# A change to a kernel

A Trainium2 kernel in raw Bass. Each change is traced through the code before it is run; then its result is given, and at the end why.

## The inputs

From the reference program:

~~~python
kernel_name = 'mk_xattn_ffn_d1_seqx_r8_f3c8b1'
~~~

The reference program's inputs, by name, type and shape:

~~~text
x: float32 [64, 64, 256]
ctx_2048: float32 [64, 64, 256]
L0_xattn_Wq: float32 [64, 64]
L0_xattn_bq: float32 [64]
L0_xattn_Wk: float32 [64, 64]
L0_xattn_bk: float32 [64]
L0_xattn_Wv: float32 [64, 64]
L0_xattn_bv: float32 [64]
L0_xattn_Wo: float32 [64, 64]
L0_xattn_bo: float32 [64]
L0_ffn_Wr: float32 [16, 256]
L0_ffn_bias: float32 [16]
L0_ffn_Wg: float32 [16, 256, 128]
L0_ffn_Wu: float32 [16, 256, 128]
L0_ffn_Wd: float32 [16, 128, 256]
L0_ffn_sWg: float32 [256, 128]
L0_ffn_sWu: float32 [256, 128]
L0_ffn_sWd: float32 [128, 256]
~~~

## The kernel

This version passes the check below. Parts that the changes do not touch are left out, as marked.

~~~python
import itertools
from contextlib import ExitStack
import concourse.bass as bass
from concourse import mybir
ALU = mybir.AluOpType
ACT = mybir.ActivationFunctionType
AX = mybir.AxisListType
F32 = mybir.dt.float32
BF16 = mybir.dt.bfloat16
I32 = mybir.dt.int32
class Step:
    def __init__(self, r, i=None, turn=4):
        self.r, self.i, self.turn = r, i, turn
    def batch(self, off=0):
        return self.r + off if self.i is None else self.turn * self.i + (self.r + off)
    def pair(self, off=0):
        h = (self.r + off) // 2
        return h if self.i is None else self.turn // 2 * self.i + h
    def mod(self, n, off=0):
        return (self.r + off) % n
    def odd_pair(self, off=0):
        return (self.r + off) // 2 % 2
    def value(self, per_batch, add):
        v = per_batch * self.r + add
        return v if self.i is None else (self.turn * per_batch) * self.i + v
    def pairs(self, off, per=1, add=0):
        v = per * ((self.r + off) // 2) + add
        return v if self.i is None else (self.turn // 2 * per) * self.i + v
    def turns(self, off, n, per, add=0):
        v = per * ((self.r + off) // n) + add
        return v if self.i is None else (self.turn // n * per) * self.i + v
    def has(self, off, n=64):
        return self.i is not None or 0 <= self.r + off < n
def wait(eng, sem, value, most=None):
    if isinstance(value, int):
        if most is not None:
            value = min(value, most)
        if value <= 0:
            return
    eng.wait_ge(sem, value)
def xattn_moe(nc, x, ctx_in, w6, bias6, rope, ident_in, w_router, b_router, w_gu, w_down,
              shared_gu, shared_down, counts, below, out):
    NB, C, T = 64, 64, 256
    P = 128
    H, D = 8, 8
    ORDER = (0, 2, 4, 6, 1, 3, 5, 7)
    NP = NB // 2
    PARTS = 3
    KR = PARTS * PARTS * D
    MROW = 96
    SCALE = float(D) ** -0.5
    EPS = 1e-5
    E, I = 16, 128
    TT = NP
# ... lines 55 to 75 left out
    def slots_for(g):
        return (2 * P * first_of(g + 1) + E * (P - 1)) // P
    LATE_COPY = 28
    PLACED = [(8 * g + 17, 6) for g in range(6)] + [(62, 6), (66, 1), (69, 2)]
# ... lines 80 to 86 stand in the diff
        def psum(name):
            return stack.enter_context(nc.psum_tensor(name, [P, 512], F32))
        def sem(name):
            return stack.enter_context(nc.semaphore(name))
# ... lines 91 to 98 stand in the diff
        ident_b = sb("ident_b", [P, P], BF16)
        eps = sb("eps", [P, 1])
        st1 = sb("st1", [P, 2, 6])
        mv1 = sb("mv1", [P, NP, 2])
        std1 = sb("std1", [P, NP])
        rstd1 = sb("rstd1", [P, NP])
        shift1 = sb("shift1", [P, NP])
        xn = sb("xn", [P, 2, T])
        work = sb("work", [P, 4, 2, T])
        rc, rs, qk, rest = [work[:, i] for i in range(4)]
        parts_sb = sb("parts_sb", [P, 2 * 2 * PARTS * T], BF16)
        parts = parts_sb[:].rearrange("p (n s k t) -> p n s k t", n=2, s=2, k=PARTS)
        QK = sb("QK", [P, 8, H, T], BF16)
        Q = [QK[:, i] for i in range(4)]
        K = [QK[:, 4 + i] for i in range(4)]
        M = sb("M", [P, 2, 2 * H])
        Mb = sb("Mb", [P, 2, 2, 2 * H], BF16)
        Mt = sb("Mt", [4 * H, 2, P], BF16)
        wide = sb("wide", [P, 8 * ROW])
        V = [wide[:, 1024 * i:1024 * i + 1024].rearrange("p (s b h e) -> p s b h e", s=2, b=2, h=H) for i in range(2)]
        Pr = [sb(f"Pr{i}", [P, 2 * T]) for i in range(H)]
        Vcols = [wide[:, 1024 * i:1024 * i + 1024] for i in range(2)]
        O = sb("O", [P, T])
        rden = sb("rden", [P, 16])
        On = [sb(f"On{i}", [P, 2, P]) for i in range(2)]
        OT = sb("OT", [P, T])
# ... lines 125 to 143 left out
        CU = sb("CU", [P, GROUPS + 1, W])
# ... lines 145 to 147 left out
        slot = sb("slot", [P, 2, TT], I32)
        small = sb("small", [P, 3, E])
        base, fill_at, ones = small[:, 0], small[:, 1].bitcast(I32), small[:, 2, 0:1]
# ... lines 151 to 166 left out
        ar = [OT[:, P * i:P * i + P] for i in range(2)]
# ... lines 168 to 172 left out
        bank_a = psum("bank_a")
        bank_b = psum("bank_b")
        tile_bank = (bank_a, bank_b)
        up_bank, mid_bank, down_bank = bank_st, (bank_o, bank_s[2]), bank_s[0:2]
        taken = [((n - 11) % 16 % 3, 1)[(n - 11) % 16 == 15] for n in range(2 * H)]
        S_BANK = (taken[:H], taken[H:])
        S_BACK = [[next(d for d in range(1, 9) if taken[H * m + k - d] == taken[H * m + k]) for k in range(H)]
                  for m in range(2)]
        s_x = [sem(f"s_xin{g}") for g in range(8)]
        s_w = sem("s_w")
# ... lines 183 to 188 stand in the diff
        s_ptw = [sem(f"s_ptw{i}") for i in range(4)]
        s_stk = [sem(f"s_stk{i}") for i in range(4)]
        s_mr = [sem(f"s_mr{i}") for i in range(2)]
# ... lines 192 to 194 left out
        s_rstd1 = sem("s_rstd1")
        s_rc1 = sem("s_rc1")
        s_xn = sem("s_xn")
# ... lines 198 to 203 stand in the diff
        s_p2 = sem("s_p2")
        s_pt = sem("s_pt")
        s_S = sem("s_S")
# ... lines 207 to 221 left out
        s_WO = sem("s_WO")
# ... lines 223 to 227 left out
        s_bo = sem("s_bo")
# ... lines 229 to 249 left out
        s_const = sem("s_const")
# ... lines 251 to 278 left out
        def steps(eng, step, first=FIRST, loop=LOOP, last=LAST, turn=4):
            for b in range(first, loop[0] if loop else last):
                step(Step(b, None, turn))
            if not loop:
                return
            with eng.Fori(loop[0] // turn, loop[1] // turn) as i:
                for r in range(turn):
                    step(Step(r, i, turn))
            for b in range(loop[1], last):
                step(Step(b, None, turn))
# ... lines 289 to 291 left out
        PAD = 64
        MINUS = -1.0058441162109375
        Qf, Kf = [q.bitcast(F32) for q in Q], [k.bitcast(F32) for k in K]
# ... lines 295 to 311 left out
        def fill_rows(half, engine):
            _, rows = nc.values_load_multi_w_load_instructions(
                fill_at[0:1, E // 2 * half:E // 2 * (half + 1)], engines=[engine], min_val=0, max_val=BLANK - P,
                skip_runtime_bounds_check_because="a region's first row and a count of at most 4096")
            return rows
        def apart(eng):
            eng.wait_ge(s_w, 48)
        block = stack.enter_context(nc.Block())
        @block.sync
        def _(sp):
            def load_x(g):
                sp.dma_start(X[:, 4 * g:4 * g + 4, :],
# ... lines 324 to 334 stand in the diff
                if not isinstance(index, int):
                    sp.compute_val(index)
                return index
            def load(dst, sems, at, off, pair):
                p = at.odd_pair(off)
                sp.dma_start(dst[:, p:p + 1, :].rearrange("p a t -> p (a t)"),
                             ctx_in.rearrange("(n p) t -> n p t", p=P)[bass.ds(pair, 1), :, :]
                             .rearrange("n p t -> (n p) t")).then_inc(sems[p], 16)
            def weights(n):
# ... lines 344 to 350 left out
                if n == 2:
                    sp.wait_ge(s_blank, 2)
                    sp.dma_start(slots[BLANK:BLANK + P, :], blank).then_inc(s_fill, 16)
# ... lines 354 to 360 stand in the diff
                sp.wait_ge(s_ST, H * NB)
                for e in range(0, E, 4):
                    for c in range(2):
                        sp.dma_start(wgu[:, e:e + 4, c, :],
                                     w_gu.rearrange("e (c p) i -> p e c i", p=P)[:, e:e + 4, c, :]).then_inc(s_gu, 16)
            def step(at):
                if at.i is None and at.r == -7:
                    for g in range(1, 8):
                        load_x(g)
                if at.i is None and 0 <= at.r < 4:
                    weights(at.r)
                if at.i is None and at.r == 60:
                    late_weights()
                if at.i is None and at.r == DRAIN:
                    expert_weights()
                if at.r % 2 == 0 and at.has(8):
                    pair = known(at.pair(8))
                    alone(s_proj, at.value(1, 6))
                    load(ctx_k, s_ck, at, 8, pair)
                if at.r % 2 == 0 and at.has(4):
                    pair = known(at.pair(4))
                    alone(s_vp, at.pairs(4, add=-1))
# ... lines 383 to 403 stand in the diff
                    alone(s_tme, at.value(1, 2))
                    c = at.mod(4, 1)
                    m = at.mod(2, 1)
                    sp.dma_start(Q[c][MROW:MROW + 2].rearrange("r h t -> r (h t)"), Mt[:, m, :]).then_inc(s_mr[m], 16)
                if at.has(5):
# ... lines 409 to 421 stand in the diff
                sp.dma_start(slots[bass.ds(row, P), :], blank).then_inc(s_fill, 16)
            def feed(at):
                if at.has(0, NS):
                    read = known(at.value(1, -7))
                    row = early[at.r] if at.i is None and at.r < 8 else nc.values_load(first_row[0:1, bass.ds(at.batch(), 1)], engines=[mybir.EngineType.SP],
# ... lines 427 to 429 left out
                    sp.dma_start(xg[:, at.mod(8), :], slots[bass.ds(row, P), :]).then_inc(s_xg[at.mod(8)], 16)
# ... lines 431 to 437 left out
            sp.wait_ge(s_PV, 2 * NB)
# ... lines 439 to 472 left out
                sp.wait_ge(s_o[i], 16 * ((GROUPS - i + 1) // 2))
        @block.gpsimd
        def _(pool):
            pieces = [(w[:], 0.0)]
            for i in range(2):
                pieces += [(V[i][:, :, :, :, 0:8], 0.0), (V[i][:, :, :, :, 9:32], 0.0), (V[i][:, :, :, :, 8:9], 1.0)]
            for n, (piece, fill) in enumerate(pieces):
                wait(pool, s_zero, n)
                nc.gpsimd.memset(piece, fill).then_inc(s_zero, 1)
            pool.wait_ge(s_zero, len(pieces))
            nc.gpsimd.memset(blank, 0.0).then_inc(s_blank, 1)
            pool.wait_ge(s_blank, 1)
            nc.gpsimd.iota(blank[:, T:T + 1].bitcast(mybir.dt.int32), pattern=[[0, 1]], base=2 * TT * P,
                           channel_multiplier=1).then_inc(s_blank, 1)
            pool.wait_ge(s_blank, 2)
# ... lines 488 to 493 stand in the diff
                if GROUP * g < LATE_COPY:
                    wait(pool, (s_second, s_first)[k], 16 * GROUP * (g - 2 if k == 0 else g + 1))
                else:
# ... lines 497 to 502 left out
            def scatter(g, k, first, end):
# ... lines 504 to 506 left out
                for n in range(first, end):
                    row = (n + GROUP * k if n >= LATE_COPY else n) % RING
                    pool.indirect_dma_start(
                        out=slots, out_offset=bass.IndirectOffsetOnAxis(ap=slot[:, k, n:n + 1], axis=0),
                        in_=ring[:, row, :], in_offset=None).then_inc((s_first, s_second)[k], 16)
            def step(at):
                if at.r % 2 == 0 and at.has(-4):
                    p = at.odd_pair(-4)
                    y, t = vv[:, p, 3:4], newton[:, 0:1]
                    if at.pair(-4) % GROUP == 0:
                        wait(pool, s_second, 16 * (at.pair(-4) - RING + GROUP))
# ... lines 518 to 520 left out
                    nc.gpsimd.tensor_tensor(t, mv2[:, p, 0:1], y, ALU.mult).then_inc(s_nw, 1)
                    wait(pool, s_nw, at.pairs(-4, 3, 2))
                    nc.gpsimd.tensor_tensor(vv[:, p, 0:1], newton[:, 2:3], t, ALU.subtract).then_inc(s_nw, 1)
# ... lines 524 to 528 left out
                if at.r in STORES and at.r < DRAIN:
                    nc.gpsimd.memset(stored, 0.0).then_inc(s_stored, 1)
                if at.has(6):
                    p, h = at.odd_pair(6), at.mod(2)
# ... lines 533 to 544 stand in the diff
                    wait(pool, s_TM, at.value(1, 1))
                    nc.gpsimd.tensor_tensor(Mb[:, c, 0, :], M[:, c, :], newton[:, 2:3].to_broadcast([P, 2 * H]),
                                            ALU.subtract).then_inc(s_hi, 1)
                    wait(pool, s_hi, at.value(1, 3))
                    nc.gpsimd.tensor_tensor(Mb[:, c, 1, :], M[:, c, :], Mb[:, c, 0, :],
# ... lines 550 to 556 stand in the diff
            for k in range(2):
                scatter(8, k, 30, 32)
            def put(at):
                if at.has(-4, NS):
                    wait(pool, s_ye, at.value(1, -3))
                    pool.indirect_dma_start(
                        out=results, out_offset=bass.IndirectOffsetOnAxis(
                            ap=ids_out[:, at.mod(8, -4):at.mod(8, -4) + 1], axis=0),
                        in_=ys[at.mod(8, -4)], in_offset=None,
                        bounds_check=2 * TT * P - 1, oob_is_err=False).then_inc(s_put[at.mod(8, -4)], 16)
# ... lines 567 to 572 stand in the diff
            def shared_silu(n):
                wait(act, s_sa, n - 1)
# ... lines 575 to 585 stand in the diff
                for k in range(H):
                    if at.has(0):
                        wait(act, s_ST, at.value(8, k + 1))
                        if k % 4 == 0:
                            wait(act, s_PV, at.value(2, -1 + k // 4))
                        nc.scalar.activation(Pr[k][:], bank_st[k % 2][:], ACT.Exp, scale=SCALE).then_inc(s_exp, 1)
                    if k == 1 and at.r % 2 == 0 and at.has(6):
                        p, pair = at.odd_pair(6), at.pair(6)
                        act.wait_ge(s_rstd1, 1 if at.i is None and pair < 4 else 2)
                        wait(act, s_proj, at.value(1, 3))
                        apart(act)
# ... lines 597 to 602 stand in the diff
                        wait(act, s_second, 16 * (at.pair(-4) // GROUP * GROUP - RING + GROUP))
                        apart(act)
                        nc.scalar.activation(ring[:, at.pair(-4) % RING, 0:T], X[:, bass.ds(at.pair(-4), 1), :].rearrange("p a t -> p (a t)"),
                                             ACT.Identity, scale=vv[:, p, 3:4], bias=vv[:, p, 0:1]).then_inc(s_xs, 1)
                    if k == 7 and at.r in (65, 66):
# ... lines 608 to 610 left out
                        nc.scalar.activation(ring[:, first + GROUP:first + GROUP + 2, 0:T],
                                             ring[:, first:first + 2, 0:T], ACT.Copy).then_inc(s_xc, 1)
                    if k == 2 and at.has(1):
                        m = at.mod(2, 1)
                        wait(act, s_TM, at.value(1, 2))
                        wait(act, s_mr[m], at.turns(1, 2, 16))
                        nc.scalar.activation(Mt[:, m, :], bank_a[:].bitcast(BF16)[0:4 * H, 0:P], ACT.Copy).then_inc(s_tme, 1)
                    if k == 2 and at.has(-1):
                        wait(act, s_PV, at.value(2, 0))
                        wait(act, s_T1, at.value(1, -1))
                        nc.scalar.activation(O[:], bank_o[:, 0:T], ACT.Copy).then_inc(s_Oe, 1)
                    if k == 0 and at.r % 2 == 1 and at.has(1):
                        wait(act, s_vp, at.pairs(1, add=1))
                        wait(act, s_PV, at.pairs(1, 4, -4))
                        nc.scalar.activation(
                            V[at.odd_pair(1)][:].rearrange("p s b h e -> p (s b h) e")[:, :, 0:D],
                            bank_a[:].rearrange("p (g e) -> p g e", e=D)[:, 0:32, :], ACT.Copy).then_inc(s_Ve, 1)
                    if k == 7 and at.r % 2 == 0 and at.has(-2):
                        wait(act, s_BT, at.pairs(-2, add=1))
                        wait(act, s_WO, at.pairs(-2))
                        nc.scalar.activation(OT[:], bank_b[:, 0:T], ACT.Copy).then_inc(s_BTe, 1)
                    if k == 0 and at.r % 2 == 0 and at.has(-6):
                        wait(act, s_xt, at.pairs(-6, add=1))
                        nc.scalar.activation(xT_all[:, at.pair(-6)], bank_b[:, 0:2 * P].rearrange("p (c n) -> p c n", c=2),
                                             ACT.Copy).then_inc(s_xte, 1)
# ... lines 636 to 641 left out
                    if (at.r, k) in ((69, 7), (70, 1)):
                        for row in fills[0:E // 4] if at.r == 69 else fills[E // 4:]:
                            act.dma_start(slots[bass.ds(row, P), :], blank).then_inc(s_fill, 16)
# ... lines 645 to 648 left out
            def tile(at, n, base):
                if at.has(0, n):
                    implied(act, at, s_g, at.value(1, base - 1))
                    wait(act, s_t, at.value(1, base + 1))
                    nc.scalar.activation(xTs[at.mod(2)][:], tile_bank[at.mod(2)][:, 0:2 * P]
                                         .rearrange("p (c n) -> p c n", c=2), ACT.Copy).then_inc(s_te, 1)
                if at.has(-3, n):
                    if at.i is None and at.r == 3:
# ... lines 657 to 659 left out
                    nc.scalar.activation(aT[at.mod(2, -3)][:, 0:P], mid_bank[at.mod(2, -3)][:, 0:P],
                                         ACT.Copy).then_inc(s_he, 1)
                if at.has(-1, n):
                    if at.i is None and at.r == 1:
# ... lines 664 to 666 left out
                    nc.scalar.activation(sg[:, at.mod(2, -1), 0:I], up_bank[at.mod(2, -1)][:, 0:I],
# ... lines 668 to 670 left out
            for n in range(EARLY, TT):
                shared_silu(n)
        @block.vector
        def _(dve):
# ... lines 675 to 681 stand in the diff
                    if p < end:
                        if p % 4 == 0 or p == first:
                            dve.wait_ge(s_x[p // 4], 16)
# ... lines 685 to 689 left out
            def scales(first, end):
# ... lines 691 to 693 left out
                nc.vector.scalar_tensor_tensor(shift1[:, first:end], mv1[:, first:end, 0], -1.0,
                                               rstd1[:, first:end], ALU.mult, ALU.mult).then_inc(s_rstd1, 1)
            stats(0, 4)
            dve.wait_ge(s_w, 48)
            nc.vector.tensor_copy(ident_b[:], ident[:]).then_inc(s_bo, 1)
            scales(0, 4)
            dve.wait_ge(s_bo, 2)
            nc.vector.tensor_tensor(beff[:], bank_a[:, 0:1], bias[:, 4:5], ALU.add).then_inc(s_beff, 1)
# ... lines 702 to 716 left out
            def constants():
# ... lines 718 to 724 left out
                nc.vector.tensor_scalar(base, cnt[:, 0:E], 1024.0, float(REGION), ALU.add, ALU.mult).then_inc(s_const, 1)
# ... lines 726 to 728 left out
            def route(g, n):
                first, size = first_of(g), SIZES[g]
                tiles, cols = slice(first, first + size), E * size
                cu, last = CU[:, g], n - 12 - size
# ... lines 733 to 755 left out
                if n >= 12 and last < 0:
                    j = n - 12
                    to = cu[:, E * j + E:E * j + 2 * E] if j < size - 1 else CU[:, g + 1, 0:E]
# ... lines 759 to 784 left out
            def shared_products(n, first, end):
                if first <= n - 1 < end:
# ... lines 787 to 789 left out
                    nc.vector.tensor_tensor(aT[j % 2][:, 0:P], sg[:, j % 2, 0:I], up_bank[j % 2][:, I:2 * I],
                                            ALU.mult).then_inc(s_sa, 1)
# ... lines 792 to 796 left out
            def tables(n):
# ... lines 798 to 803 left out
                if n == 1:
                    nc.vector.tensor_copy(fill_at, bank_a[:, 256 - E:256]).then_inc(s_fill_at, 1)
# ... lines 806 to 828 left out
                if n == 11:
                    op = nc.vector.scalar_tensor_tensor(tab_f[:, 1:2], tile_no[:, 1:2], float(P), tab_f[:, 1:2],
                                                        ALU.mult, ALU.add)
# ... lines 832 to 835 left out
            def variance(pair):
                wait(dve, s_mv2, pair + 1)
                nc.vector.tensor_scalar(vv[:, pair % 2, 0:1], mv2[:, pair % 2, 1:2], EPS, None, ALU.add).then_inc(s_guess, 1)
            rest_of_pairs = {-6: (4, 6), -5: (6, 14), -4: (14, 23), -3: (23, NP)}
            def step(at):
                for k in range(H):
# ... lines 842 to 845 left out
                    if at.has(2):
                        c = at.mod(2)
# ... lines 848 to 853 left out
                    if k == 2 and at.r % 2 == 1 and at.has(-3):
                        pair = at.pair(-3)
                        xp = X[:, bass.ds(pair, 1), :].rearrange("p a t -> p (a t)")
                        wait(dve, s_WO, at.pairs(-3, add=1))
                        nc.vector.scalar_tensor_tensor(xp, bank_b[:, 0:T], beff[:, 0:1], xp,
                                                       ALU.add, ALU.add).then_inc(s_x2, 1)
                    if k == 3 and at.r % 2 == 1 and at.has(-3):
                        nc.vector.bn_stats(st2[:], X[:, bass.ds(at.pair(-3), 1), :]
                                           .rearrange("p a t -> p (a t)")).then_inc(s_st2, 1)
                    if k == 4 and at.r % 2 == 1 and at.has(-3):
                        nc.vector.bn_aggr(mv2[:, at.odd_pair(-3), :], st2[:]).then_inc(s_mv2, 1)
                    if k == 0 and at.r % 2 == 0 and at.has(-4) and at.pair(-4) < NP - 1:
                        variance(at.pair(-4))
                    if (at.r, k) == (65, 5):
                        variance(NP - 1)
                    if k == 2 and at.r % 2 == 0 and at.has(-6):
                        if at.i is None and at.r == 6:
# ... lines 871 to 874 left out
                        nc.vector.tensor_tensor(LG[:, bass.ds(E * at.pair(-6), E)], bank_b[:, 0:E],
                                                br[:], ALU.add).then_inc(s_lge, 1)
                    if k == 4 and at.has(6):
# ... lines 878 to 886 stand in the diff
                        o = o.rearrange("p a j (g e) -> p a j g e", g=2)
                        wait(dve, s_T1, at.value(1, 0))
                        wait(dve, s_On, at.value(1, -1))
                        nc.vector.reciprocal(rden[:].rearrange("p (a j g) -> p a j g", a=2, g=2),
                                             o[:, :, :, :, D]).then_inc(s_rc, 1)
                        wait(dve, s_rc, at.value(1, 0))
                        half = at.mod(2, -1)
                        if half == 0:
                            wait(dve, s_BT, at.pairs(-1, add=-1))
                        nc.vector.tensor_tensor(
                            On[at.odd_pair(-1)][:, :, C * half:C * half + C]
                            .rearrange("p a (j g e) -> p a j g e", g=2, e=D), o[:, :, :, :, 0:D],
                            rden[:].rearrange("p (a j g o) -> p a j g o", a=2, g=2, o=1)
                            .to_broadcast([P, 2, H // 2, 2, D]),
                            ALU.mult).then_inc(s_On, 1)
# ... lines 902 to 908 left out
                    if (at.r, k) == (70, 6):
                        dve.wait_ge(s_tabt, 1)
                        nc.vector.tensor_copy(table[:], bank_a[0:1, 2 * P:4 * P].rearrange("p (a n) -> p a n", a=2)).then_inc(s_owner, 1)
                    if (at.r, k) == (71, 1):
                        dve.wait_ge(s_PV, 2 * NB)
                        dve.wait_ge(s_BT, NP)
                        nc.vector.tensor_tensor(prob[:, 1, :], m1[:, 1, :], m1[:, 0, :], ALU.subtract)
                        nc.vector.tensor_tensor(by_expert(Lm), by_expert(LG), over_experts(m1[:, 0, :]),
                                                ALU.subtract).then_inc(s_ex, 1)
                if at.i is None and at.r in rest_of_pairs:
                    stats(*rest_of_pairs[at.r])
                if at.i is None and at.r == 0:
                    scales(4, NP)
            steps(dve, step)
            def product(at, n, base):
                if at.has(-1, n):
                    implied(dve, at, s_h, at.value(1, base - 2))
                    wait(dve, s_si, at.value(1, base))
                    nc.vector.tensor_tensor(ar[at.mod(2, -1)][:], sg[:, at.mod(2, -1), 0:I],
                                            up_bank[at.mod(2, -1)][:, I:2 * I], ALU.mult).then_inc(s_a, 1)
            def slot_products(at):
                product(at, NS, 0)
                if at.has(-1, NS):
                    wait(dve, s_put[at.mod(8, -1)], at.turns(-1, 8, 16))
                    nc.vector.tensor_copy(ids_out[:, at.mod(8, -1):at.mod(8, -1) + 1],
                                          xg[:, at.mod(8, -1), T:T + 1].bitcast(I32)).then_inc(s_idc, 1)
                if at.has(-4, NS):
                    wait(dve, s_d, at.value(1, -3))
                    implied(dve, at, s_put[at.mod(8, -4)], at.turns(-4, 8, 16))
                    nc.vector.tensor_copy(ys[at.mod(8, -4)], down_bank[at.mod(2)][:, 0:T]).then_inc(s_ye, 1)
            def gates(n):
# ... lines 940 to 944 left out
                if n == 2:
                    then(nc.vector.tensor_tensor(prob[:, 1, :], prob[:, 0, :], prob[:, 3, :], ALU.mult))
# ... lines 947 to 950 left out
                if n == 5:
                    nc.vector.tensor_tensor(gate[:, 0, :], prob[:, 3, :], prob[:, 0, :], ALU.mult)
                    then(nc.vector.tensor_tensor(gate[:, 1, :], prob[:, 1, :], prob[:, 0, :], ALU.mult))
            def combine(g, j):
# ... lines 955 to 961 left out
                nc.vector.scalar_tensor_tensor(X[:, p, :], pair_in[:, g % 3, k, n, :], gate[:, k, p:p + 1], X[:, p, :],
                                               ALU.mult, ALU.add).then_inc((s_hs, s_comb)[k], 1)
# ... lines 964 to 978 left out
                shared_products(n, EARLY, TT)
            for g in range(7, GROUPS):
                for j in range(2 * SIZES[g]):
# ... lines 982 to 990 stand in the diff
                    wait(pe, sem_, value, most)
            def readers(at, bank):
                even = at.r % 2 == 0
                if bank is bank_a:
                    return ((s_tme, at.value(1, 1), NB), (s_On, at.value(1, -1), NB),
                            (s_Ve, at.pairs(0 if even else 1, add=1), NP))
                last, norm = (-4, -8) if even else (-3, -7)
                return ((s_rope, at.value(1, 6), NB), (s_BTe, at.pairs(last, add=1), NP),
                        (s_x2, at.pairs(-4 if even else -5, add=1), NP),
                        (s_xte, at.pairs(norm if even else -7, add=1), NP), (s_lge, at.pairs(norm, add=1), NP))
            def shared_matmuls(n, first, end):
                if first <= n < end:
                    wait(pe, s_sa, n - 1)
                    wait(pe, s_xte, n + 1)
                    for u in range(2):
                        for c in range(2):
                            last = nc.tensor.matmul(up_bank[n % 2][:, I * u:I * u + I], sgu[:, c, I * u:I * u + I],
                                                    xT_all[:, n, c, :], start=(c == 0), stop=(c == 1))
                    last.then_inc(s_sg, 1)
# ... lines 1010 to 1015 left out
            def values(at, group):
# ... lines 1017 to 1021 left out
                b = at.mod(2, off)
                for chunk in range(2):
                    for j in range(4):
                        first = 32 * (H * (2 * chunk + b) + 2 * j + group) - (D + 1) * group
                        last = nc.tensor.matmul(bank_o[32 * j:32 * j + 32, 0:T],
                                                Vcols[at.odd_pair(off)][:, first:first + 32],
                                                Pr[4 * group + j][:, T * chunk:T * chunk + T],
                                                start=(group == 0 and chunk == 0), stop=(group == 1 and chunk == 1))
                last.then_inc(s_PV, 1)
            def step(at):
                even = at.r % 2 == 0
                for k in range(H):
                    if at.has(2):
                        c = at.mod(4, 2)
                        if k == 0:
                            v = 32 * ((at.r + 2) // 4 + 1)
                            wait(pe, s_stk[c], v if at.i is None else 32 * at.i + v)
                        wait(pe, s_red, at.value(8, 16 + k + 1 - S_BACK[at.mod(2)][k]))
                        for t in range(2):
                            last = nc.tensor.matmul(bank_s[S_BANK[at.mod(2)][k]][:, T * t:T * t + T],
                                                    Q[c][0:KR, ORDER[k], P * t:P * t + P], K[c][0:KR, ORDER[k], :],
                                                    start=True, stop=True)
                        last.then_inc(s_S, 1)
                    if k == 4 and at.has(6):
                        p = at.odd_pair(6)
                        if even:
                            wait(pe, s_xn, at.pairs(6, add=1))
                            held(at, bank_b, (s_lge, at.pairs(-6, add=1), NP))
                        else:
# ... lines 1051 to 1060 stand in the diff
                            m = at.mod(2)
                            v = 16 * (at.r // 2 + 1)
                            wait(pe, s_mr[m], v if at.i is None else 32 * at.i + v)
                        wait(pe, s_exp, at.value(8, k - 1))
                        for s in range(2):
                            last = nc.tensor.matmul(bank_st[k % 2][:, T * s:T * s + T],
                                                    K[c][0:MROW + 2, ORDER[k], P * s:P * s + P],
                                                    Q[c][0:MROW + 2, ORDER[k], :], start=True, stop=True)
# ... lines 1069 to 1075 stand in the diff
                        held(at, bank_b, (s_xte, at.pairs(-6, add=1), NP))
                        for c in range(2):
                            last = nc.tensor.matmul(bank_b[:, 0:E], xT_all[:, at.pair(-6), c, :], wr[:, c, :],
                                                    start=(c == 0), stop=(c == 1))
                        last.then_inc(s_lg, 1)
                    if k == 2 and at.has(1):
# ... lines 1082 to 1084 left out
                        held(at, bank_a, (s_On, at.value(1, -1), NB) if even else (s_Ve, at.pairs(1, add=1), NP))
                        nc.tensor.transpose(bank_a[:].bitcast(BF16)[0:4 * H, 0:P],
                                            Mb[:, at.mod(2, 1)].rearrange("p a h -> p (a h)"),
# ... lines 1088 to 1090 left out
                    if k == 4 and at.has(-1):
                        wait(pe, s_Oe, at.value(1, 0))
                        held(at, bank_a, (s_tme, at.value(1, 2), NB))
                        if (at.r - 1, 6) in PLACED and not at.has(1):
                            wait(pe, s_rt, placed(PLACED.index((at.r - 1, 6)), 1) - 1)
                        for t in range(2):
                            last = nc.tensor.transpose(bank_a[:, P * t:P * t + P], O[:, P * t:P * t + P], ident[:])
                        last.then_inc(s_T1, 1)
                    if k == 6 and at.has(0):
                        values(at, 0)
                    if even and k == 6 and at.has(-2):
                        wait(pe, s_On, at.value(1, 0))
                        held(at, bank_b, (s_rope, at.value(1, 7), NB))
                        if at.i is None:
                            wait(pe, s_lge, at.pairs(-6, add=1))
                        for t in range(2):
                            last = nc.tensor.transpose(bank_b[:, P * t:P * t + P], On[at.odd_pair(-2)][:, t, :], ident[:])
                        last.then_inc(s_BT, 1)
                    if even and k == 7 and at.has(2):
                        p = at.odd_pair(2)
                        wait(pe, s_cv[p], at.turns(2, 4, 16, 16))
                        held(at, bank_a, (s_On, at.value(1, 0), NB))
                        if at.i is None:
# ... lines 1114 to 1120 stand in the diff
                        held(at, bank_b, (s_rope, at.value(1, 7), NB))
                        if at.i is None:
                            wait(pe, s_x2, at.pairs(-3, add=1), NP)
                        for c in range(2):
                            last = nc.tensor.transpose(bank_b[:, P * c:P * c + P],
                                                       ring[:, at.pair(-5) % RING, P * c:P * c + P], ident[:])
                        last.then_inc(s_xt, 1)
                    g = PLACED.index((at.r, k)) if (at.r, k) in PLACED else -1
                    if g >= 0:
                        cols = E * SIZES[g]
                        wait(pe, s_rt, ranked(g, 12 + SIZES[g]))
                        held(at, bank_a, (s_On, at.value(1, 0), NB))
                        nc.tensor.matmul(bank_a[:, 0:cols], low[:, 0, :], MM[:, 0:cols], start=True, stop=False)
                        nc.tensor.matmul(bank_a[:, 0:cols], low[:, 1, :], CU[:, g, 0:cols], start=False,
                                         stop=True).then_inc(s_pos, 1)
                        if g == GROUPS - 1:
                            nc.tensor.matmul(bank_a[:, 256 - NC:256], low[:, 1, :], CU[:, 1:GROUPS + 1, 0:E],
                                             start=True, stop=True).then_inc(s_carry, 1)
                    if (at.r, k) == (70, 5):
                        pe.wait_ge(s_tab, 13)
                        for c in range(2):
                            last = nc.tensor.matmul(bank_a[0:1, P * (2 + c):P * (3 + c)], tab_f[:, c:c + 1], ident[:],
                                                    start=True, stop=True)
                        last.then_inc(s_tabt, 1)
                    n = shared_tile(at, k)
                    if n == 0:
                        pe.wait_ge(s_late, 32)
                        pe.wait_ge(s_exp, H * NB)
                        pe.wait_ge(s_red, H * NB)
                    shared_matmuls(n, 0, EARLY)
            pe.wait_ge(s_bo, 2)
            pe.wait_ge(s_zero, 7)
            steps(pe, step)
            pe.wait_ge(s_owner, 1)
            def tile(at, n, base, load, gate_up, down):
                if at.has(0, n):
# ... lines 1157 to 1159 left out
                    for c in range(2):
                        last = nc.tensor.transpose(tile_bank[at.mod(2)][:, P * c:P * c + P],
                                                   rows_[:, P * c:P * c + P], ident[:])
                    last.then_inc(s_t, 1)
                if at.has(-1, n):
                    m = at.mod(2, -1)
                    implied(pe, at, s_te, at.value(1, base))
                    if at.i is None and at.r == 1:
# ... lines 1168 to 1170 left out
                    for c in range(2):
                        last = nc.tensor.matmul(up_bank[m][:, 0:2 * I], xTs[m][:, c, :], weights(c),
                                                start=(c == 0), stop=(c == 1))
                    last.then_inc(s_g, 1)
# ... lines 1175 to 1190 left out
            def slot_rows(at):
                wait(pe, s_xg[at.mod(8)], at.turns(0, 8, 16, 16))
# ... lines 1193 to 1216 left out
def kernel(**inputs):
# ... lines 1218 to 1220 left out
    H, D, T = 8, 8, 256
    x = np.ascontiguousarray(np.asarray(inputs["x"]).reshape(4096, T))
    ctx = np.ascontiguousarray(np.asarray(inputs["ctx_2048"]).reshape(4096, T))
    def by_channel(a, turn=0):
# ... lines 1225 to 1227 left out
    w6 = np.stack([by_channel(g["Wq"]).T, by_channel(g["Wq"], 4).T, by_channel(g["Wk"]).T,
# ... lines 1229 to 1234 left out
    one = np.stack([np.cos(ang), np.sin(ang) * sign], axis=1).astype(np.float32)
    rope = np.tile(np.repeat(one, H, axis=0), (2, 1, 1))
    arrays = {"x_dram": x, "ctx_dram": ctx, "w6": np.ascontiguousarray(w6),
              "bias6": np.ascontiguousarray(np.tile(b6, (2, 1))), "rope": np.ascontiguousarray(rope),
              "ident_dram": np.eye(128, dtype=np.float32)}
    m = {n: np.asarray(inputs["L0_ffn_" + n]) for n in ("Wr", "bias", "Wg", "Wu", "Wd", "sWg", "sWu", "sWd")}
    E, P = 16, 128
# ... lines 1242 to 1256 left out
~~~

## The check

Each version is built for the chip and then run in the instruction-level simulator with its race detector on. The run must end, and the outputs must be finite and agree with the reference within bounds. A version can fail by a data race, a semaphore race, a deadlock, NaN or inf, wrong values, a read of memory that it has not written, or a refusal by the build. The simulator fills memory that was never written with NaN and refuses most reads of bytes that still belong to an earlier tile.

## Change 1, to the kernel above

~~~diff
--- before.py
+++ after.py
@@ -80,7 +80,7 @@
     slots = nc.dram_tensor("slots", (BLANK + P, ROW), F32, kind="Internal").ap()
     results = nc.dram_tensor("results", (2 * TT * P, T), F32, kind="Internal").ap()
     SLOTS = PARTS + 2 * PARTS - 1
-    scratch = nc.dram_tensor("parts", (NB, SLOTS, C, T), BF16, kind="Internal").ap()
+    scratch = nc.dram_tensor("parts", (NP, SLOTS, P, T), BF16, kind="Internal").ap()
     with ExitStack() as stack:
         def sb(name, shape, dt=F32):
             return stack.enter_context(nc.sbuf_tensor(name, shape, dt))
@@ -91,8 +91,10 @@
         X = sb("X", [P, NP, T])
         ctx_kv = sb("ctx_kv", [P, 4, T])
         ctx_k, ctx_v = ctx_kv[:, 0:2], ctx_kv[:, 2:4]
-        w = sb("w", [P, 6, P])
+        w = sb("w", [P, 4, P])
         bias = sb("bias", [P, 6])
+        bias_qk = sb("bias_qk", [P, 4])
+        turned = sb("turned", [P, T])
         beff = sb("beff", [P, 1])
         tab = sb("tab", [P, 2, T])
         ident = sb("ident", [P, P])
@@ -183,6 +185,7 @@
         s_zero = sem("s_zero")
         s_pad = sem("s_pad")
         s_padc = sem("s_padc")
+        s_padq = sem("s_padq")
         s_wd = sem("s_wd")
         s_ck = [sem(f"s_ck{i}") for i in range(2)]
         s_cv = [sem(f"s_cv{i}") for i in range(2)]
@@ -198,6 +201,9 @@
         s_proj = sem("s_proj")
         s_vp = sem("s_vp")
         s_rope = sem("s_rope")
+        s_cos = sem("s_cos")
+        s_bias = sem("s_bias")
+        s_turn = sem("s_turn")
         s_qk = sem("s_qk")
         s_p1 = sem("s_p1")
         s_r1 = sem("s_r1")
@@ -324,11 +330,17 @@
                              x.rearrange("(n p) t -> p n t", p=P)[:, 4 * g:4 * g + 4, :]).then_inc(s_x[g], 16)
             load_x(0)
             sp.dma_start(bias[:], bias6).then_inc(s_w, 16)
-            sp.dma_start(tab[:], rope).then_inc(s_w, 16)
+            sp.dma_start(tab[:].rearrange("p a t -> p (a t)"),
+                         bass.AP(tensor=rope.tensor, offset=rope.offset,
+                                 ap=[[H * 2 * T, D], [0, 2 * H], [1, 2 * T]])).then_inc(s_w, 16)
             sp.dma_start(ident[:], ident_in).then_inc(s_w, 16)
             sp.wait_ge(s_zero, 1)
-            sp.dma_start(w[0:C, :, 0:C], w6).then_inc(s_wd, 16)
-            sp.dma_start(w[C:P, :, C:P], w6).then_inc(s_wd, 16)
+            for b in range(2):
+                rows = slice(C * b, C * b + C)
+                for n in range(2):
+                    sp.dma_start(w[rows, n].rearrange("p (d b h) -> p d b h", d=D, b=2)[:, :, b],
+                                 w6[:, 2 * n].rearrange("p (d h) -> p d h", d=D)).then_inc(s_wd, 16)
+                sp.dma_start(w[rows, 2:4, rows], w6[:, 4:6]).then_inc(s_wd, 16)
             def alone(sem_, value):
                 wait(sp, sem_, known(value))
             def known(index):
@@ -354,7 +366,7 @@
                 sp.dma_start(wd[:, e:e + 4, :], w_down[e:e + 4].rearrange("e p t -> p e t")).then_inc(s_wx, 16)
             def late_weights():
                 for n in range(4):
-                    sp.wait_ge(s_ptw[n], (32, 64)[n % 2] * NP // 2)
+                    sp.wait_ge(s_ptw[n], (16, 32)[n % 2] * NP // 2)
                 sp.dma_start(sgu, shared_gu.rearrange("(c p) i -> p c i", p=P)).then_inc(s_late, 16)
                 sp.dma_start(sd, shared_down).then_inc(s_late, 16)
             def expert_weights():
@@ -383,21 +395,22 @@
                     load(ctx_v, s_cv, at, 4, pair)
                 if at.i is None and at.r == -3:
                     sp.wait_ge(s_pad, 3)
-                    sp.wait_ge(s_padc, 6)
+                    sp.wait_ge(s_padc, 3)
+                    sp.wait_ge(s_padq, 3)
                 if at.has(3):
                     batch = known(at.batch(3))
                     c = at.mod(4, 3)
-                    q_written, k_written = known(at.turns(3, 4, 32, 32)), known(at.turns(3, 4, 64, 64))
+                    q_written, k_written = known(at.turns(3, 4, 16, 16)), known(at.turns(3, 4, 32, 32))
                     used = known(at.value(8, 0))
                     alone(s_ptw[2 * at.odd_pair(3)], q_written)
                     alone(s_ptw[2 * at.odd_pair(3) + 1], k_written)
                     alone(s_ST, used)
-                    src = scratch[bass.ds(batch, 1)].rearrange("a s c t -> (a s) (c t)")
-                    for dst, slot, turn in ((Q[c], 0, 0), (K[c], PARTS, C * T)):
-                        g = src[slot:slot + 1]
-                        rows = [[H * T, PARTS * D], [turn, PARTS], [1, H * T]]
+                    g = scratch[batch // 2]
+                    for dst, slot, turn in ((Q[c], 0, 0), (K[c], PARTS, P * T)):
+                        rows = [[2 * H * T, PARTS * D], [turn, PARTS], [1, H * T]]
                         sp.dma_start(dst[0:KR].rearrange("r h t -> r (h t)"),
-                                     bass.AP(tensor=g.tensor, offset=g.offset, ap=rows)).then_inc(s_stk[c], 16)
+                                     bass.AP(tensor=g.tensor, offset=g.offset + slot * P * T + batch % 2 * H * T,
+                                             ap=rows)).then_inc(s_stk[c], 16)
                 if at.has(1):
                     if at.r in STORES and at.r < DRAIN:
                         sp.wait_ge(s_stored, held_by_stores(at.r))
@@ -409,13 +422,11 @@
                     pair = known(at.pair(5))
                     alone(s_pt, at.value(1, 6))
                     n, qk_ = at.mod(4, 5), at.mod(2, 5)
-                    dst = scratch.rearrange("(n b) s c t -> n b c s t", b=2)
-                    for half in range(2):
-                        to = dst[bass.ds(pair, 1), half:half + 1].rearrange("n b c s t -> (n b c) s t")
-                        own = parts[C * half:C * half + C, at.odd_pair(5), qk_]
-                        sp.dma_start(to[:, PARTS * qk_:PARTS * qk_ + PARTS], own).then_inc(s_ptw[n], 16)
-                        if qk_:
-                            sp.dma_start(to[:, 2 * PARTS:SLOTS], own[:, 0:PARTS - 1, :]).then_inc(s_ptw[n], 16)
+                    to = scratch[pair].rearrange("s p t -> p s t")
+                    own = parts[:, at.odd_pair(5), qk_]
+                    sp.dma_start(to[:, PARTS * qk_:PARTS * qk_ + PARTS], own).then_inc(s_ptw[n], 16)
+                    if qk_:
+                        sp.dma_start(to[:, 2 * PARTS:SLOTS], own[:, 0:PARTS - 1, :]).then_inc(s_ptw[n], 16)
             steps(sp, step)
             sp.wait_ge(s_fill_at, 1)
             for row in fill_rows(0, mybir.EngineType.SP):
@@ -488,6 +499,8 @@
             nc.gpsimd.memset(ring[:, :, T + 1:ROW], 0.0).then_inc(s_id, 1)
             nc.gpsimd.iota(tile_no[:, 0:1].bitcast(I32), pattern=[[0, 1]], base=0,
                            channel_multiplier=1).then_inc(s_const, 1)
+            for i in range(1, 4):
+                nc.gpsimd.memset(Qf[i][PAD:P], 0.0).then_inc(s_padq, 1)
             numbered = [1]
             def number(g, k):
                 first = GROUP * g % RING
@@ -533,12 +546,10 @@
                     wait(pool, s_rope, at.value(1, 7))
                     wait(pool, s_pt, at.value(1, 5))
                     nc.gpsimd.tensor_tensor(qk[:, h], rc[:, h], rs[:, h], ALU.add).then_inc(s_qk, 1)
-                    wait(pool, s_ptw[at.mod(4, 6)], at.turns(6, 4, 64 if h else 32))
+                    wait(pool, s_ptw[at.mod(4, 6)], at.turns(6, 4, 32 if h else 16))
                     nc.gpsimd.tensor_tensor(parts[:, p, h, 0, :], rc[:, h], rs[:, h], ALU.add).then_inc(s_p1, 1)
                     wait(pool, s_p1, at.value(1, 7))
                     nc.gpsimd.tensor_tensor(rest[:, h], qk[:, h], parts[:, p, h, 0, :], ALU.subtract).then_inc(s_r1, 1)
-                    nc.gpsimd.tensor_tensor(parts[:, p, h, 1, :], qk[:, h], parts[:, p, h, 0, :],
-                                            ALU.subtract).then_inc(s_p2, 1)
                 if at.has(2):
                     c = at.mod(2)
                     wait(pool, s_red, at.value(8, 24))
@@ -550,7 +561,10 @@
                                             ALU.subtract).then_inc(s_msp, 1)
                 if at.has(6):
                     p, h = at.odd_pair(6), at.mod(2)
+                    nc.gpsimd.tensor_tensor(parts[:, p, h, 1, :], qk[:, h], parts[:, p, h, 0, :],
+                                            ALU.subtract).then_inc(s_p2, 1)
                     wait(pool, s_p2, at.value(1, 7))
+                    wait(pool, s_r1, at.value(1, 7))
                     nc.gpsimd.tensor_tensor(parts[:, p, h, 2, :], rest[:, h], parts[:, p, h, 1, :],
                                             ALU.subtract).then_inc(s_pt, 1)
             steps(pool, step)
@@ -567,6 +581,15 @@
             steps(pool, put, 0, None, NS + 4)
         @block.scalar
         def _(act):
+            for d in range(D):
+                rows = bias6[H * d:H * d + H]
+                act.dma_start(bias_qk[2 * H * d:2 * H * d + 2 * H],
+                              bass.AP(tensor=rows.tensor, offset=rows.offset, ap=[[C * 6, 2], [6, H], [1, 4]])).then_inc(s_bias, 16)
+            def copy_pad(i):
+                nc.scalar.activation(Kf[i][PAD:P], Kf[0][PAD:P], ACT.Copy).then_inc(s_padc, 1)
+            act.wait_ge(s_pad, 2)
+            for i in range(1, 3):
+                copy_pad(i)
             act.wait_ge(s_mv1, 4)
             nc.scalar.activation(std1[:, 0:4], mv1[:, 0:4, 1], ACT.Sqrt, bias=eps[:, 0:1]).then_inc(s_std1, 1)
             fills = []
@@ -575,11 +598,8 @@
                 wait(act, s_sg, n + 1)
                 nc.scalar.activation(sg[:, n % 2, 0:I], up_bank[n % 2][:, 0:I], ACT.Silu).then_inc(s_ssi, 1)
             def step(at):
-                if at.i is None and at.r == -5:
-                    act.wait_ge(s_pad, 3)
-                    for i in range(1, 4):
-                        nc.scalar.activation(Qf[i][PAD:P], Qf[0][PAD:P], ACT.Copy).then_inc(s_padc, 1)
-                        nc.scalar.activation(Kf[i][PAD:P], Kf[0][PAD:P], ACT.Copy).then_inc(s_padc, 1)
+                if at.r == -4:
+                    copy_pad(3)
                 if at.i is None and at.r == -2:
                     act.wait_ge(s_mv1, NP)
                     nc.scalar.activation(std1[:, 4:NP], mv1[:, 4:NP, 1], ACT.Sqrt, bias=eps[:, 0:1]).then_inc(s_std1, 1)
@@ -597,6 +617,12 @@
                         nc.scalar.activation(xn[:, p, :], X[:, bass.ds(pair, 1), :].rearrange("p a t -> p (a t)"),
                                              ACT.Identity, scale=rstd1[:, bass.ds(pair, 1)],
                                              bias=shift1[:, bass.ds(pair, 1)]).then_inc(s_xn, 1)
+                    if k == 4 and at.has(6):
+                        wait(act, s_cos, at.value(1, 7))
+                        wait(act, s_rope, at.value(1, 6))
+                        for half in range(2):
+                            nc.scalar.activation(turned[C * half:C * half + C], bank_b[C - C * half:P - C * half, 0:T],
+                                                 ACT.Copy).then_inc(s_turn, 1)
                     if k == 6 and at.r % 2 == 0 and at.has(-4):
                         p = at.odd_pair(-4)
                         wait(act, s_nw, at.pairs(-4, 3, 3))
@@ -675,7 +701,7 @@
             nc.vector.memset(eps[:], EPS)
             nc.vector.memset(newton[:, 1:2], -0.5)
             nc.vector.memset(newton[:, 2:3], 0.0)
-            for piece, fill in ((Qf[0][PAD:P], 0.0), (Kf[0][PAD:MROW], 0.0), (Kf[0][MROW:P], MINUS)):
+            for piece, fill in ((Kf[0][PAD:MROW], 0.0), (Kf[0][MROW:P], MINUS), (Qf[0][PAD:P], 0.0)):
                 nc.vector.memset(piece, fill).then_inc(s_pad, 1)
             def stats(first, end):
                 for p in range(first, end + 1):
@@ -878,9 +904,14 @@
                         h = at.mod(2)
                         wait(dve, s_proj, at.value(1, 7))
                         wait(dve, s_p1, at.value(1, 5))
-                        nc.vector.scalar_tensor_tensor(rc[:, h, :], bank_b[:, 0:T], bias[:, 2 * h:2 * h + 1],
-                                                       tab[:, 0, :], ALU.add, ALU.mult)
-                        nc.vector.scalar_tensor_tensor(rs[:, h, :], bank_b[:, T:2 * T], bias[:, 2 * h + 1:2 * h + 2],
+                        if at.r == -6:
+                            dve.wait_ge(s_bias, 16 * D)
+                        nc.vector.scalar_tensor_tensor(rc[:, h, :], bank_b[:, 0:T], bias_qk[:, 2 * h:2 * h + 1],
+                                                       tab[:, 0, :], ALU.add, ALU.mult).then_inc(s_cos, 1)
+                    if k == 5 and at.has(6):
+                        h = at.mod(2)
+                        wait(dve, s_turn, at.value(2, 14))
+                        nc.vector.scalar_tensor_tensor(rs[:, h, :], turned[:], bias_qk[:, 2 * h + 1:2 * h + 2],
                                                        tab[:, 1, :], ALU.add, ALU.mult).then_inc(s_rope, 1)
                     if k == 5 and at.has(-1):
                         o = bank_a[:, 0:T].rearrange("p (a j e) -> p a j e", a=2, e=32)[:, :, :, 0:2 * D + 2]
@@ -982,9 +1013,9 @@
                     combine(g, j)
         @block.tensor
         def _(pe):
-            pe.wait_ge(s_wd, 32)
+            pe.wait_ge(s_wd, 96)
             pe.wait_ge(s_w, 48)
-            nc.tensor.matmul(bank_a[:, 0:1], w[:, 5, :], bias[:, 5:6], start=True, stop=True).then_inc(s_bo, 1)
+            nc.tensor.matmul(bank_a[:, 0:1], w[:, 3, :], bias[:, 5:6], start=True, stop=True).then_inc(s_bo, 1)
             pe.wait_ge(s_beff, 1)
             def held(at, bank, main):
                 for sem_, value, most in ((main,) if at.i is not None else (main, *readers(at, bank))):
@@ -1051,10 +1082,8 @@
                             wait(pe, s_ck[p], at.turns(5, 4, 16, 16))
                             held(at, bank_b, (s_x2, at.pairs(-3, add=1), NP))
                         source = xn if even else ctx_k
-                        for r in range(2):
-                            last = nc.tensor.matmul(bank_b[:, T * r:T * r + T], w[:, r if even else 2 + r, :],
-                                                    source[:, p, :], start=True, stop=True)
-                        last.then_inc(s_proj, 1)
+                        nc.tensor.matmul(bank_b[:, 0:T], w[:, 0 if even else 1, :], source[:, p, :],
+                                         start=True, stop=True).then_inc(s_proj, 1)
                     if at.has(0):
                         c = at.mod(4)
                         if k == 0:
@@ -1069,7 +1098,7 @@
                         last.then_inc(s_ST, 1)
                     if not even and k == 1 and at.has(-3):
                         held(at, bank_b, (s_BTe, at.pairs(-3, add=1), NP))
-                        nc.tensor.matmul(bank_b[:, 0:T], w[:, 5, :], OT[:], start=True, stop=True).then_inc(s_WO, 1)
+                        nc.tensor.matmul(bank_b[:, 0:T], w[:, 3, :], OT[:], start=True, stop=True).then_inc(s_WO, 1)
                     if even and k == 2 and at.has(-6):
                         if at.i is None and at.r == 6:
                             pe.wait_ge(s_wr, 64)
@@ -1114,7 +1143,7 @@
                             wait(pe, s_tme, at.value(1, 2))
                         for s in range(2):
                             last = nc.tensor.matmul(bank_a[:, P * s:P * s + P], ctx_v[:, p, P * s:P * s + P],
-                                                    w[:, 4, :], start=True, stop=True)
+                                                    w[:, 2, :], start=True, stop=True)
                         last.then_inc(s_vp, 1)
                     if not even and k == 7 and at.has(-5):
                         wait(pe, s_xs, at.pairs(-5, add=1))
~~~

### Trace

1. Hunks, in order.
- `scratch` becomes (32, 8, 128, 256).
- `w` goes from 6 to 4 planes; `bias_qk` [128,4] and `turned` [128,256] are new.
- New semaphores: `s_padq`, `s_cos`, `s_bias`, `s_turn`.
- SP: `tab` gets a broadcast source; `w` is loaded by six DMAs on `s_wd`.
- `late_weights` totals on `s_ptw` are halved.
- SP, r = -3: waits `s_padc` 3 and `s_padq` 3; new Q/K read pattern.
- SP part stores: one DMA (Q) or two (K) per step.
- Pool: memsets of `Qf[1..3][64:128]`; `s_ptw` wait halved; `s_p2` op moved; `s_r1` wait added.
- ACT: eight `bias_qk` DMAs; `copy_pad` 1, 2 early and 3 at r = -4; two `bank_b` copies into `turned`.
- DVE: pad order changed; `rc` at k = 4, `rs` at k = 5.
- PE: `s_wd` 96; one projection matmul; planes 5 → 3 and 4 → 2.

2. Are `batch // 2`, `batch % 2` and `scratch[pair]` plain integers? `LOOP` is left out. The printed Pool step branches in Python on `at.pair(-4) % GROUP == 0`, which needs an integer, so the steps are taken as unrolled.

3. Weights. Projection output partition is now 16d + 8b + h. For b = 1, n = 1, rows 64..127 receive `w6[:, 2]` (Wk) column 8d + h at column 16d + 8 + h. The other columns keep the zero of `(w[:], 0.0)`, ordered by `sp.wait_ge(s_zero, 1)`. `w[rows, 2:4, rows]` takes `w6[:, 4:6]`, so old plane 4 is plane 2 and old plane 5 is plane 3, matching the three renamed uses. DMA count is 2 × 3 = 6, giving 96, equal to `pe.wait_ge(s_wd, 96)`.

4. Tables. `tab` partition 16d + j reads `rope` at offset d·8·512, row 8d. `np.repeat(one, H, axis=0)` puts angle d there; the last read ends in row 56. `s_w` still totals 48. `bias_qk` for d = 7: partitions 112..127 take `bias6` rows 56 + h and 120 + h, columns 0..3, last row 127. Eight DMAs give 128 = `16 * D`, waited at r = -6 before the first read, and only the full count is waited.

5. Does `turned` equal the removed second projection? half = 0 copies `bank_b[64:128]` to `turned[0:64]`, half = 1 copies `bank_b[0:64]` to `turned[64:128]`. A shift of 64 partitions is d → (d + 4) mod 8 with b and h kept, in either direction. That matches the argument of `by_channel(g["Wq"], 4)`, whose body is left out. The sign is in the table (`np.sin(ang) * sign`), and bias column 2h + 1 is indexed by output channel. Values agree on the printed lines.

6. Scratch layout. The store writes partition p of part s at slot·128·256 + p·256. The read starts at `slot * P * T + batch % 2 * H * T` with row step 2·8·256. Row i = 8·part + d lands on partition 16d + 8b of slot `slot` + part and spans 8 heads. For K the highest slot is 3 + 2 + 2 = 7, below `SLOTS` = 8. Slots 3..5 come from the first K store and 6..7 from the second, so every byte read was written.

7. `s_ptw` counts. Store j = r + 5 adds 16 (even j) or 32 (odd j) to `s_ptw[j % 4]`. Batch 0 waits 16 and 32 on semaphores 0 and 1; batch 5 (pair 2) waits 32 and 64 on the same two; batch 63 waits 256 and 512 on 2 and 3. `late_weights` gives 16·32//2 = 256 and 512, the final totals. Pool at j = 4 waits 16 on semaphore 0 (store 0 done), at j = 63 it waits 32·15 = 480. Could a later store fill an SP wait? Pair 2 is read at r = 1 and 2, and the next store on semaphore 0 (j = 8) is issued at r = 3, after those waits.

8. `bank_b`, now read by DVE and ACT. The Trainium skill, "PSUM — Partial Sum Buffer", warns that two engines on one bank and quadrant collide even when both read. At r = -6: `s_proj` 1 → `rc` read → `s_cos` 1 → ACT `wait(act, s_cos, 1)` → two copies → `s_turn` 2 → `rs` → `s_rope` 1. At r = 57 the values are 64, 128, 64. The next PE writers of `bank_b` are the k = 6 and k = 7 transposes, held on `s_rope` r + 7, and later steps through `readers` with `s_rope` r + 6. Each `s_rope` value follows both copies. The `x2` and `LG` reads by DVE finish before the projection through `held` on `s_x2` and `s_lge`. No pair overlaps.

9. `turned` reuse. `wait(act, s_rope, at.value(1, 6))` is the previous step's `rs`, 0 at r = -6. `rs` is written after `wait(dve, s_p1, r + 5)` at k = 4, the Pool read of step r - 2. Pool's `s_rope` wait covers `rc` through the `s_cos` chain.

10. A cycle from the new waits? DVE's `rs` needs ACT past Exp k = 4, which needs `s_ST` 8r + 5 and `s_PV` 2r. On PE the k = 4 order is scores, projection, then transposed scores waiting `s_exp` 8r + 3. The k = 4 scores wait `s_red` at most 8r + 20, the k = 3 reduction, which precedes `rc`. PE's `s_rope` r + 7 wait comes at k = 6, behind everything ACT needs at k = 4. `s_exp` 8r + 6, behind the copies, is first waited at PE k = 7. Lines 842 to 845, 848 to 853 and 1088 to 1090 are left out. The printed waits form no ring.

11. Pads. `act.wait_ge(s_pad, 2)` covers the two `Kf[0]` memsets, now first of the three pad memsets on DVE's queue, so rows 64..127 are written before `copy_pad`. `copy_pad(3)` reads `Kf[0][64:128]`, and the K[0] DMA overwrites rows 0..71 only after `sp.wait_ge(s_padc, 3)`. ACT reaches r = -4 needing only projections at -6 and -5, whose context load SP issues earlier. The removed wait for `s_pad` 3 guarded reads of `Qf[0]`, which are gone; SP keeps its own. `Qf[1..3]` get three memsets, matched by `s_padq` 3.

12. Pool reorder. The moved op reads `qk` and part 0 after `wait(pool, s_p1, r + 7)` and writes part 1 after the `s_ptw` wait of the same step. Part 2 waits `s_p2` and `s_r1` at r + 7, each counted once per step. `qk[:, h]` is rewritten at r + 2 behind `s_pt` r + 7.

13. Legality and space. `rs` has `turned`, `tab` and `bias_qk` all starting at partition 0, so their start partitions agree, as the Trainium skill, "VectorE: DVE Perf Modes", asks of SBUF inputs. ScalarE may read PSUM and writes fp32 to SBUF. On an ACT input and output starting at different partitions (64 and 0) the Trainium skill does not say, so this stays open. SBUF changes by -1024 + 1024 + 16 bytes.

14. Weighing. No certain fault was met: counts, layouts and orderings all close. The riskiest new access is ACT's read of `bank_b`, closed in front by `wait(act, s_cos, at.value(1, 7))` and behind by `wait(dve, s_turn, at.value(2, 14))` feeding `s_rope`. What remains possible is a refusal of the partition-shifted copy or of a hand-built DMA pattern, then a mismatch in unseen host code. The version is expected to pass.

Verdict before the run: it passes the check (chance of passing: 82 in 100).

### Result

The version failed with a data race.

~~~text
RaceCondition: Serialization hazard (Pool instruction with Q7 core 4 writing SBUF partitions 64-79 then Pool instruction with Q7 core 0 writing SBUF partitions 64-79): the earlier instruction is Pool instruction #16 and engine Pool is only synchronized with Pool instructions through #14 when the current instruction issues; two Q7 cores both reading, or both writing, the same 16 SBUF partitions at the same time can corrupt data and hang the Pool engine (seen on trn2 hardware). Make the Pool engine wait for the earlier instruction's completion before it issues the current one.
Earlier instruction:
I-1738 :  PL Iota out=[dt.int32@tile_no_set:[[2, 128], [1, 1]]] pattern=[[0, 1]] base=0 channel_multiplier=1  update:S[s_const]++1
Current instruction:
I-1739 :  PL Memset out=[dt.float32@QK_set+525312:[[8192, 64], [1, 1024]]] mode=Const constant=0  update:S[s_padq]++1
~~~

## Trying a fix

The message names two Pool writes. The `tile_no` iota, #16, covers 128 partitions, so Q7 core 4 writes 64-79. The new `nc.gpsimd.memset(Qf[i][PAD:P], 0.0)` starts at partition 64; cores count from there, so core 0 writes 64-79. No wait separates them: `pool.wait_ge(s_blank, 2)` covers only the earlier `blank` iota, consistent with #14, and the full-width `ring` memset lies between. The added memset loop set it off. A repair that keeps these memsets on Pool must order the loop against full-width Pool work on both sides, since later Pool steps span 128 partitions too. Placing it directly after the `s_blank` wait gives the front order, and a wait for `s_padq` 3 gives the back.

~~~diff
--- before.py
+++ after.py
@@ -497,9 +497,10 @@
                            channel_multiplier=1).then_inc(s_blank, 1)
             pool.wait_ge(s_blank, 2)
+            for i in range(1, 4):
+                nc.gpsimd.memset(Qf[i][PAD:P], 0.0).then_inc(s_padq, 1)
+            pool.wait_ge(s_padq, 3)
             nc.gpsimd.memset(ring[:, :, T + 1:ROW], 0.0).then_inc(s_id, 1)
             nc.gpsimd.iota(tile_no[:, 0:1].bitcast(I32), pattern=[[0, 1]], base=0,
                            channel_multiplier=1).then_inc(s_const, 1)
-            for i in range(1, 4):
-                nc.gpsimd.memset(Qf[i][PAD:P], 0.0).then_inc(s_padq, 1)
             numbered = [1]
             def number(g, k):
~~~

All earlier Pool writes are complete at the `s_blank` wait. The three pad memsets use the same cores on the same partitions and write different bytes (`Qf[1]`, `Qf[2]`, `Qf[3]`), so they need no wait between them, and `s_padq` 3 closes them before the `ring` memset. Only Pool raises `s_padq`, and its total stays 3 for SP, so no deadlock arises. The remaining risk is a second fault that this early stop hid, such as the shifted `bank_b` copies, the new scratch patterns or left-out lines. Chance of passing: 80 in 100.

The patched version passed the check.

The pass confirms that the reported hazard is gone and that no other fault shows in this check; the patched version was not run on a chip. The patch cures the fault with real completion waits on both sides of the memsets. It gives up their overlap with the `ring` memset and the `tile_no` iota, and keeps the rest of the change. No run tested the added `s_padq` wait apart from the move.

## Why change 1 failed

The deciding rule comes from the message: two Q7 cores must not both read, or both write, the same 16 SBUF partitions at once. Here both write, and the tensors differ. Before the change the printed `Qf` pads were written by DVE and ACT, so no Pool neighbour was involved. Consecutive Pool instructions are no barrier between the Q7 cores. The message says that such an overlap can corrupt data and hang the Pool engine, as seen on trn2; this kernel was not run on a chip.

The trace in hindsight. Step 11 stopped short: "`Qf[1..3]` get three memsets, matched by `s_padq` 3." The count is true, but in the failing version only SP waits for it. The step did not ask whether Pool queue order makes the memsets safe beside their Pool neighbours.

The printed code showed the iota directly above with no Pool wait in between. It showed `PAD = 64`, so that these memsets start away from partition 0, and it showed the `pieces` loop, which waits on `s_zero` before each further memset.

Step 14's "orderings all close" is therefore false. The `s_ptw` totals of step 7 and the `bank_b` chain of step 8 hold. The partition-shifted copies into `turned` and the hand-built DMA patterns, left open in steps 13 and 14, stand unchanged in the patched version and were not faults in this check.

To carry over. Q7 cores are counted from an operand's start partition. When a change adds a Pool compute instruction, as the one on `Qf[i][PAD:P]`, compare its operands with those of the Pool instructions before and after it. Where different cores would both read, or both write, the same 16 partitions, check that Pool waits for the earlier instruction's completion before it issues the later one, even if the tensors differ. A semaphore that only another engine waits on does not by itself give that order.
